# A change to a kernel

A Trainium2 kernel in raw Bass. Each change is traced through the code before it is run; then its result is given, and at the end why.

## The inputs

From the reference program:

~~~python
kernel_name = 'mk_macaron_d1_jaxref_r8_b293f8'
~~~

The reference program's inputs, by name, type and shape:

~~~text
L0_attn_x: float32 [2, 2048, 128]
L0_attn_rope_cos: float32 [508, 4]
L0_attn_rope_sin: float32 [508, 4]
L0_attn_wq: float32 [128, 128]
L0_attn_wk: float32 [128, 128]
L0_attn_wv: float32 [128, 128]
L0_attn_wo: float32 [128, 128]
L0_attn_q_norm_w: float32 [8]
L0_attn_k_norm_w: float32 [8]
L0_ffn_gate_w: float32 [8, 128]
L0_ffn_w_gate: float32 [8, 128, 176]
L0_ffn_w_up: float32 [8, 128, 176]
L0_ffn_w_down: float32 [8, 176, 128]
L0_ffn_sw_gate: float32 [128, 176]
L0_ffn_sw_up: float32 [128, 176]
L0_ffn_sw_down: float32 [176, 128]
L0_ffn_shared_gate_w: float32 [1, 128]
~~~

## The kernel

This version passes the check below. Parts that the changes do not touch are left out, as marked.

~~~python
from contextlib import ExitStack
import concourse.bass as bass
from concourse import mybir
F32 = mybir.dt.float32
F32R = mybir.dt.float32r
BF16 = mybir.dt.bfloat16
I32 = mybir.dt.int32
ALU = mybir.AluOpType
ACT = mybir.ActivationFunctionType
AX = mybir.AxisListType
P = 128
D = 128
BATCH, SEQ = 2, 2048
T = BATCH * SEQ
NT = T // P
BLK = 512
NB = T // BLK
TPB = BLK // P
BPS = SEQ // BLK
E = 8
I = 176
# ... lines 22 to 26 left out
HEADS, HD = 16, 8
HD1 = HD + 1
BH = BATCH * HEADS
# ... lines 30 to 36 left out
PRIME = 1
# ... lines 38 to 49 left out
def prime(eng, *sems):
    for s in sems:
        eng.sem_inc(s, PRIME)
def build(nc, x_in, rope_cos, rope_sin, wq, wk, wv, wo, q_norm_w, k_norm_w, gate_w, w_gate, w_up,
# ... lines 54 to 57 left out
    q_rows = nc.dram_tensor("q_rows", (BH, HD, 3, SEQ), BF16).ap()
    k_rows = nc.dram_tensor("k_rows", (BH, HD, 3, SEQ), BF16).ap()
    sum_rows = nc.dram_tensor("sum_rows", (BH, HD1, SEQ), F32).ap()
    inv_rows = nc.dram_tensor("inv_rows", (BH, SEQ), F32).ap()
    comb_rows = [nc.dram_tensor("comb_rows" + tag, (E + 1, T), F32).ap() for tag in ("1", "3")]
    nc.disable_value_cache = True
    with ExitStack() as ctx:
        def sb(name, shape, dt=F32):
            return ctx.enter_context(nc.sbuf_tensor(name, shape, dt))
        def sem(name):
            return ctx.enter_context(nc.semaphore(name))
        ps = ctx.enter_context(nc.psum_tensor("ps", [P, 8, BLK], F32))
# ... lines 70 to 93 left out
        with ExitStack() as weights_ctx:
# ... lines 95 to 99 left out
            norm_phase(nc, sem, "n1", ps, x, stats, xnT, ident, gateT, logits,
                       weights=list(zip(raw_w, (wgate, wup, wdown), w_loaded, W_DMAS)),
                       late=((loaded, 16 * 3),))
        comb_stored = sem("r1_comb_stored")
        routing_phase(nc, sem, "r1", ps, logits, rank, ident, combT, comb_rows[0], comb_stored)
        with ExitStack() as next_ctx:
# ... lines 106 to 108 left out
            expert_phase(nc, sem, "e1", ps, x, xnT, wgate, wup, wdown, comb_rows[0], comb_stored, ident, q_head,
                         stats=stats, beside=nxt)
# ... lines 111 to 114 left out
        with ExitStack() as sums_ctx:
            def kept(name, shape, dt=F32):
                return sums_ctx.enter_context(nc.sbuf_tensor("at_" + name, shape, dt))
            sums_stored = sem("sums_stored")
            late = Late(sem, kept, ps, x, stats, xnT, ident, gateT, logits, rank, combT, comb_rows[1], woT,
                        sum_rows, inv_rows, sums_stored)
            attention_phase(nc, sem, kept, ps, v, identb, q_head, k_head, vals, q_rows, k_rows, qk_loaded,
                            qk_stored, sum_rows, sums_stored, late)
            expert_phase(nc, sem, "e3", ps, x, xnT, wgate, wup, wdown, comb_rows[1], late.comb_stored, ident,
                         q_head + k_head[:1], out_dram=out_dram, beside=late, sums_stored=sums_stored)
def load_phase(nc, sem, sb, g):
    ps, ident, raw_w = g["ps"], g["ident"], g["raw_w"]
# ... lines 127 to 129 left out
    turned = sem("ld_turned")
    copied = sem("ld_copied")
    lows = sem("ld_lows")
    with ExitStack() as tmp:
# ... lines 134 to 190 left out
        def _(pe):
            pe.wait_ge(consts, 16 * 15)
            for i in range(4):
                pe.transpose(ps[:, i, 0:D], raw[:, i, :], ident[:]).then_inc(turned, 1)
            pe.transpose(ps[:, 4, 0:E + 1], raw_gate[:], ident[0:E + 1, 0:E + 1]).then_inc(turned, 1)
            pe.matmul(ps[:, 5, 0:2], dim_rows[:], raw_nw[:], start=True, stop=True).then_inc(turned, 1)
            for i in range(2):
                for n in range(TPB):
                    last = pe.transpose(ps[0:HD // 2, 6 + i, n * P:(n + 1) * P], raw_rope[:, i, n, :], ident[:])
                last.then_inc(turned, 1)
            pe.wait_ge(lows, 4)
            for i in range(2):
                pe.wait_ge(copied, 7 + i)
                pe.matmul(ps[:, i, :], pair_rows[:, i, :], ropeT[:, i, :], start=True, stop=True).then_inc(turned, 1)
        @block.vector
        def _(dve):
# ... lines 207 to 214 left out
            for i in range(BUFS):
                dve.memset(g["vals"][i][:, :, HD:HD1], 1.0)
                dve.memset(g["vals"][i][:, :, HD1:32], 0.0)
# ... lines 218 to 221 left out
            dve.wait_ge(turned, 6)
            small = [(g[w], ps[:, i, 0:D]) for i, w in enumerate(("wqT", "wkT", "wvT"))]
            small.append((g["gateT"], ps[:, 4, 0:E + 1]))
            for parts, made in small:
                dve.tensor_copy(parts[HI][:, 0:made.shape[-1]], made).then_inc(copied, 1)
            dve.tensor_copy(g["woT"][:], ps[:, 3, 0:D]).then_inc(copied, 1)
            dve.tensor_scalar(g["norm_w"][:, 0:1], ps[:, 5, 0:1], float(HD) ** -0.5, None, ALU.mult).then_inc(copied, 1)
            for i in range(2):
                dve.wait_ge(turned, 7 + i)
                dve.tensor_copy(ropeT[:, i, :], ps[0:HD // 2, 6 + i, :]).then_inc(copied, 1)
            dve.wait_ge(copied, 4)
            for parts, made in small:
# ... lines 234 to 237 left out
            for i in range(2):
                dve.wait_ge(turned, 9 + i)
                dve.tensor_copy(g["rope"][:, i, :], ps[:, i, :])
def norm_phase(nc, sem, tag, ps, x, stats, xnT, ident, gateT=None, logits=None,
               weights=(), late=None):
    step = sem(tag + "_step")
    rooted = sem(tag + "_rooted")
    w_rounded = sem(tag + "_w_rounded")
    normed = sem(tag + "_normed")
    turned = sem(tag + "_turned")
# ... lines 248 to 255 left out
    with ExitStack() as tmp:
        def tb(name, shape):
            return tmp.enter_context(nc.sbuf_tensor(f"{tag}_{name}", shape, F32))
        total = tb("total", [P, NT])
        diff = tb("diff", [P, NT])
        within = tb("within", [P, NT])
        mean = tb("mean", [P, NT])
# ... lines 263 to 267 left out
        xn = tb("xn", [P, 2, TPB, D])
# ... lines 269 to 271 left out
        def _(dve):
            even, odd = stats[:, :, 0:3], stats[:, :, 3:6]
            dve.tensor_tensor(total[:], even[:, :, 1], odd[:, :, 1], ALU.add).then_inc(step, 1)
            dve.tensor_tensor(diff[:], even[:, :, 1], odd[:, :, 1], ALU.subtract).then_inc(step, 1)
            dve.tensor_tensor(within[:], even[:, :, 2], odd[:, :, 2], ALU.add).then_inc(step, 1)
            dve.wait_ge(step, 3)
            dve.scalar_tensor_tensor(between[:], diff[:], 0.25, diff[:], ALU.mult, ALU.mult).then_inc(step, 1)
            dve.tensor_scalar(spread[:], within[:], 1.0 / D, LN_EPS, ALU.mult, ALU.add).then_inc(step, 1)
            dve.tensor_scalar(mean[:], total[:], 0.5, None, ALU.mult).then_inc(step, 1)
            dve.wait_ge(step, 6)
            dve.tensor_tensor(var[:], between[:], spread[:], ALU.add).then_inc(step, 1)
            dve.wait_ge(rooted, 1)
            dve.reciprocal(rstd[:], std[:]).then_inc(step, 1)
            dve.wait_ge(step, 8)
            def low(b):
                dve.wait_ge(rounded, b + 1)
                cols = slice(b * BLK, (b + 1) * BLK)
                dve.tensor_tensor(xnT[LO][:, cols], ps[:, TURNED + b % BANKS, :], xnT[HI][:, cols].bitcast(F32),
                                  ALU.subtract).then_inc(rest, 1)
            for b in range(NB):
                if b >= 2:
                    dve.wait_ge(turned, b - 1)
                for j in range(TPB):
                    n = b * TPB + j
                    last = dve.tensor_scalar(xn[:, b % 2, j, :], x[:, n, :], mean[:, n:n + 1], rstd[:, n:n + 1],
                                             ALU.subtract, ALU.mult)
                last.then_inc(normed, 1)
# ... lines 299 to 302 left out
        def _(pe):
# ... lines 304 to 319 left out
            for b in range(NB + 4):
                if b < NB:
                    pe.wait_ge(normed, b + 1)
                    if b >= BANKS:
                        pe.wait_ge(rest, b - BANKS + 1)
                    for j in range(TPB):
                        last = pe.transpose(ps[:, TURNED + b % BANKS, j * P:(j + 1) * P], xn[:, b % 2, j, :], ident[:])
                    last.then_inc(turned, 1)
# ... lines 328 to 332 left out
        def _(act):
            act.wait_ge(step, 7)
            act.activation(std[:], var[:], ACT.Sqrt).then_inc(rooted, 1)
            for b in range(NB + 4):
                if b < NB:
                    act.wait_ge(turned, b + 1)
# ... lines 339 to 356 left out
        def _(pool):
            for i, (raw, parts, _, _) in enumerate(weights):
                pool.wait_ge(w_rounded, i + 1)
                for c in range(0, CH * P, W_PIECE):
                    cols = slice(c, c + W_PIECE)
                    pool.tensor_tensor(flat(parts[LO])[:, cols], raw[:, cols], flat(parts[HI])[:, cols].bitcast(F32),
                                       ALU.subtract)
        if late is not None:
            @block.sync
            def _(sp):
                for one in late:
                    sp.wait_ge(*one)
def routing_phase(nc, sem, tag, ps, logits, rank, ident, combT, comb_rows, comb_stored):
    step = sem(tag + "_step")
# ... lines 371 to 373 left out
    turned = sem(tag + "_turned")
# ... lines 375 to 377 left out
    with ExitStack() as tmp:
# ... lines 379 to 385 left out
        both = tb("both", [P, NT, E])
# ... lines 387 to 393 left out
        def _(dve):
            count = [0]
            def then(ins):
                count[0] += 1
                ins.then_inc(step, 1)
                dve.wait_ge(step, count[0])
# ... lines 400 to 405 left out
            then(dve.tensor_tensor(prob[:], ex[:], wide(top[:, 2, :]), ALU.mult))
            then(dve.tensor_reduce(top[:, 0, :], prob[:], AX.X, ALU.max))
            then(dve.tensor_tensor(key[:], prob[:], wide(top[:, 0, :]), ALU.is_equal))
            then(dve.tensor_tensor(key[:], key[:], rank[:].unsqueeze(1).broadcast_to([P, NT, E]), ALU.mult))
            then(dve.tensor_reduce(top[:, 3, :], key[:], AX.X, ALU.max))
            then(dve.tensor_tensor(first[:], key[:], wide(top[:, 3, :]), ALU.is_equal))
            then(dve.scalar_tensor_tensor(rest[:], first[:], -2.0, prob[:], ALU.mult, ALU.add))
            then(dve.tensor_reduce(top[:, 1, :], rest[:], AX.X, ALU.max))
            then(dve.tensor_tensor(key[:], rest[:], wide(top[:, 1, :]), ALU.is_equal))
            then(dve.tensor_tensor(key[:], key[:], rank[:].unsqueeze(1).broadcast_to([P, NT, E]), ALU.mult))
# ... lines 416 to 420 left out
            then(dve.tensor_tensor(both[:], both[:], prob[:], ALU.mult))
            then(dve.tensor_tensor(comb[:, :, 0:E], both[:], wide(top[:, 5, :]), ALU.mult))
            then(dve.tensor_scalar(ex9[:], ex9[:], 1.0, None, ALU.add))
            dve.reciprocal(comb[:, :, E:NE], ex9[:]).then_inc(split, 1)
            for b in range(1, NB, 2):
                dve.wait_ge(turned, b + 1)
# ... lines 427 to 429 left out
        def _(act):
            act.activation(ex9[:], logits[:, :, E:NE], ACT.Exp, scale=-1.0).then_inc(exped, 1)
            act.wait_ge(shifted, 1)
            act.activation(ex[:], ex[:], ACT.Exp).then_inc(exped, 1)
            for b in range(0, NB, 2):
                act.wait_ge(turned, b + 1)
# ... lines 436 to 438 left out
        def _(pe):
            pe.wait_ge(split, 1)
            for b in range(NB):
# ... lines 442 to 445 left out
                last.then_inc(turned, 1)
        @block.sync
        def _(sp):
            for n in range(NB // 2):
                cols = slice(2 * n * BLK, 2 * (n + 1) * BLK)
# ... lines 451 to 453 left out
def expert_phase(nc, sem, tag, ps, x, xnT, wgate, wup, wdown, comb_rows, comb_stored, ident, room, stats=None,
                 out_dram=None, beside=None, sums_stored=None):
# ... lines 456 to 464 left out
    turned = sem(tag + "_turned")
    added = sem(tag + "_added")
    stored = sem(tag + "_stored")
# ... lines 468 to 476 left out
    with ExitStack() as tmp:
# ... lines 478 to 489 left out
        GATE, UP, Y, YT = 0, 1, 6, 7
        UPS, DRAIN = 4, 13
        SIDE = (UP + 4, YT)
# ... lines 493 to 496 left out
        def _(pe):
            def up(n):
                blk, c = divmod(n, CH)
                cols, tokens = slice(c * P, (c + 1) * P), slice(blk * BLK, (blk + 1) * BLK)
# ... lines 501 to 514 left out
                for m, (wp, xp) in enumerate(PASSES):
                    last = pe.matmul(ps[:, UP + n % UPS, :], wup[wp][:, cols], xnT[xp][:, tokens],
                                     start=(m == 0), stop=(m == len(PASSES) - 1))
                last.then_inc(upped, 1)
            def down(n):
                blk, c = divmod(n, CH)
                pe.wait_ge(hidden_ready, n + 1)
                if c == 0:
                    pe.wait_ge(summed_kept, blk + PRIME)
                for m, (wp, hp) in enumerate(PASSES):
                    last = pe.matmul(ps[:, Y, :], wdown[wp][0:rows[c], c, :], hidden[hp][n % HIDDENS][0:rows[c], :],
                                     start=(c == 0 and m == 0), stop=(c == CH - 1 and m == len(PASSES) - 1))
                last.then_inc(downed, 1)
            for s in range(N + DOWN_AFTER + DRAIN):
                if s < N:
# ... lines 530 to 536 stand in the diff
                    pe.wait_ge(added, blk + PRIME)
                    beside.leave_bank(pe, blk)
                    for j in range(TPB):
                        tr = pe.transpose(ps[:, YT, j * P:(j + 1) * P], yT[:, j * P:(j + 1) * P], ident[:])
                    tr.then_inc(turned, 1)
        @block.scalar
        def _(act):
            def gate(n):
                r = rows[n % CH]
                act.wait_ge(gated, n + 1)
                if n >= 2:
                    act.wait_ge(weighted, n - 1)
                act.activation(silu[0:r, n % 2, :], ps[0:r, gate_bank(n), :], ACT.Silu).then_inc(silued, 1)
            def high(n):
                r = rows[n % CH]
# ... lines 552 to 556 left out
            for s in range(N + DOWN_AFTER + DRAIN):
                if s < N:
                    gate(s)
                beside.beside_act(act, s, SIDE)
# ... lines 561 to 567 left out
        def _(pool):
            for n in range(N):
# ... lines 570 to 574 left out
                pool.tensor_tensor(part[0:r, n % 2, :], silu[0:r, n % 2, :], cw[0:r, n % CW, :],
                                   ALU.mult).then_inc(weighted, 1)
                beside.beside_pool(pool, n)
        @block.vector
        def _(dve):
            def multiply(n):
# ... lines 581 to 586 left out
                dve.tensor_tensor(ps[0:rows[c], UP + n % UPS, :], part[0:rows[c], n % 2, :], up,
                                  ALU.mult).then_inc(product, 1)
# ... lines 589 to 593 left out
            prime(dve, added)
            for s in range(N + DOWN_AFTER + DRAIN):
# ... lines 596 to 600 left out
                if c == CH - 1 and 0 <= blk < NB:
                    dve.wait_ge(turned, blk + 1)
                    tiles = x[:, blk * TPB:(blk + 1) * TPB, :].rearrange("p n d -> p (n d)")
                    dve.scalar_tensor_tensor(tiles, ps[:, YT, :], 0.5, tiles, ALU.mult, ALU.add).then_inc(added, 1)
                blk, j = divmod(s - DOWN_AFTER - 1 - CH, CH)
                if stats is not None and j < TPB and 0 <= blk < NB:
                    if j == 0:
                        dve.wait_ge(added, blk + 1 + PRIME)
                    dve.bn_stats(stats[:, blk * TPB + j, :], x[:, blk * TPB + j, :]).then_inc(beside.counted, 1)
                beside.beside_dve(dve, s, SIDE)
        @block.sync
        def _(sp):
# ... lines 613 to 617 left out
            def store(blk):
                sp.wait_ge(added, blk + 1 + PRIME)
                sp.dma_start(out_dram[:, blk * TPB:(blk + 1) * TPB, :],
                             x[:, blk * TPB:(blk + 1) * TPB, :]).then_inc(stored, 16)
            if sums_stored is None:
# ... lines 623 to 625 left out
            for n in range(NB * CH):
                if n >= CW:
                    sp.wait_ge(weighted, n - CW + 1)
                if sums_stored is not None:
                    beside.beside_sp(sp, n)
# ... lines 631 to 637 left out
            if out_dram is not None:
                sp.wait_ge(stored, 16 * NB)
def qkv_phase(nc, sem, ps, xnT, weights, norm_w, head_mean, swap, rope, ident, v, q_rows, k_rows,
              q_head, k_head, qk_loaded, stored):
# ... lines 642 to 652 left out
    normed = sem("qk_normed")
# ... lines 654 to 671 left out
    with ExitStack() as tmp:
# ... lines 673 to 684 left out
        def _(pe):
            def project(m):
                cols = ORDER[m] * BLK
                for i in range(2):
                    if m >= 2:
                        pe.wait_ge(normed, 2 * (m - 2) + i + 1)
# ... lines 691 to 694 left out
            def project_v(m):
                if m >= 1:
                    pe.wait_ge(v_kept, m)
                for j in range(TPB):
                    tokens = slice(ORDER[m] * BLK + j * P, ORDER[m] * BLK + (j + 1) * P)
# ... lines 700 to 703 left out
            def mean(m):
# ... lines 705 to 722 left out
            def exchange(m):
                for i in range(2):
                    pe.wait_ge(normed, 2 * m + i + 1)
# ... lines 726 to 731 left out
            for m in range(NB):
                mean(m)
# ... lines 734 to 742 left out
        def _(act):
# ... lines 744 to 756 left out
            for m in range(NB):
# ... lines 758 to 760 left out
                act.activation(root[:], ps[:, MEAN, 0:FACTORS], ACT.Sqrt, bias=eps[:]).then_inc(rooted, 1)
# ... lines 762 to 775 left out
                for i in range(2):
                    act.wait_ge(roped if m < len(turned_blocks) else normed, 2 * m + i + 1)
                    if m >= PARTS:
                        act.wait_ge(stored[m % PARTS], 16 * 2 * (m // PARTS))
                    act.activation(parts[:, m % PARTS, i, 0, :], qn[:, m % 2, i, :], ACT.Copy).then_inc(part0, 1)
        @block.vector
        def _(dve):
# ... lines 783 to 792 left out
            for m in range(NB):
# ... lines 794 to 800 left out
                for i in range(2):
                    dve.wait_ge(spread_kept, 2 * m + i + 1)
                    dve.scalar_tensor_tensor(qn[:, par, i, :], ps[:, QK + 2 * par + i, :], norm_w[:, i:i + 1],
                                             rstd[:, par, i, :], ALU.mult, ALU.mult).then_inc(normed, 1)
                if m < len(turned_blocks):
                    for i in range(2):
                        dve.wait_ge(normed, 2 * m + i + 1)
                        dve.tensor_tensor(left[:, m % PARTS, i, :], qn[:, par, i, :], rope[:, 0, :], ALU.mult).then_inc(cosed, 1)
                    for i in range(2):
                        dve.wait_ge(swapped, 2 * m + i + 1)
                        dve.tensor_tensor(rstd[:, par, i, :], ps[:, SWAP, :], rope[:, 1, :], ALU.mult).then_inc(sined, 1)
# ... lines 812 to 825 left out
        def _(sp):
            for m in range(NB):
                b, n = divmod(ORDER[m], BPS)
                for i, rows in enumerate((q_rows, k_rows)):
                    sp.wait_ge(part2, 2 * m + i + 1)
                    heads = rows[b * HEADS:(b + 1) * HEADS, :, :, n * BLK:(n + 1) * BLK]
                    sp.dma_start(heads.rearrange("h d j t -> (h d) j t"), parts[:, m % PARTS, i, :, :]).then_inc(stored[m % PARTS], 16)
                if m == FIRST_DONE:
                    for i in range(PARTS):
                        sp.wait_ge(stored[i], 16 * 2 * len(range(i, m + 1, PARTS)))
# ... lines 836 to 840 left out
def load_head(sp, q, k, q_rows, k_rows, loaded):
    for base in (HALF, 0):
        for part in range(3):
            first = PAIRS.index((part, 0))
            times = 3 - part
            rows = slice(base + first * HD, base + (first + times) * HD)
# ... lines 847 to 849 left out
SUM_DMAS = BPS
# ... lines 851 to 853 left out
GROUPS = ((0, HEADS, 8), (HEADS, BH - LAST_HEADS, 8), (BH - LAST_HEADS, BH, 32))
DEN_COLS = (slice(0, 256), slice(256, 512), slice(512, 576))
assert all((b - a) * m <= P and SEQ // m == c.stop - c.start for (a, b, m), c in zip(GROUPS, DEN_COLS))
def attention_phase(nc, sem, kept, ps, v, identb, q, k, vals, q_rows, k_rows, qk_loaded, qk_stored,
                    sum_rows, sums_stored, late):
    UNITS = 2 * BH
# ... lines 860 to 884 left out
    sums_kept = sem("at_sums_kept")
    def turned_at(u):
        return 0 if u == 0 else 1 + (u - 1) * ENTRIES + CHUNKS * (TURN + 1)
    def entry(t, c):
        u, g = divmod(t, KT)
        return 1 + u * ENTRIES + g * CHUNKS + c + (1 if g > TURN and u < UNITS - 1 else 0)
    def head_done(h):
        return (h + 1) * 2 * KT + PRIME
    with ExitStack() as tmp:
        mx = [kept(f"mx{i}", [P, TILES, 2]) for i in range(BUFS)]
        neg = [kept(f"neg{i}", [P, TILES]) for i in range(BUFS)]
        res = kept("res", [P, TILES])
        zero = kept("zero", [P, TILES])
        mparts = [kept(f"mparts{i}", [P, MR, TILES], BF16) for i in range(BUFS)]
        mrows = kept("mrows", [MR * TILES, P], BF16)
        sums = kept("sums", [P, BLK])
# ... lines 901 to 909 stand in the diff
                head = v[:].rearrange("p b h t d -> p (b h) t d")[:, h, :, :]
                pool.tensor_copy(vals[h % BUFS][:, :, 0:HD], head).then_inc(values_placed, 1)
            def split(u):
                i, at = u % BUFS, u * VSTEPS
                pool.wait_ge(max_found, u + 1)
                if u >= BUFS:
                    pool.wait_ge(scored, turned_at(u - BUFS) + 1)
                pool.tensor_tensor(mparts[i][:, 0, :], neg[i][:], zero[:], ALU.add).then_inc(max_split, 1)
                pool.wait_ge(max_split, at + 1)
                pool.tensor_tensor(res[:], neg[i][:], mparts[i][:, 0, :], ALU.subtract).then_inc(max_split, 1)
                pool.wait_ge(max_split, at + 2)
                pool.tensor_tensor(mparts[i][:, 1, :], res[:], zero[:], ALU.add).then_inc(max_split, 1)
                pool.wait_ge(max_split, at + 3)
                pool.tensor_tensor(mparts[i][:, 2, :], res[:], mparts[i][:, 1, :], ALU.subtract).then_inc(max_split, 1)
            late.set_exponent(pool)
            pool.memset(zero[:], 0.0).then_inc(max_zeroed, 1)
            for h in range(BUFS):
                place(h)
            pool.wait_ge(max_zeroed, 1)
            for u in range(UNITS):
                split(u)
                h, half = divmod(u, 2)
                if half == 0 and h >= 2 and h - 2 + BUFS < BH:
                    pool.wait_ge(weighed, head_done(h - 2))
                    place(h - 2 + BUFS)
# ... lines 935 to 949 stand in the diff
                load_head(sp, q[i], k[i], q_rows[h], k_rows[h], qk_loaded[i])
            prime(sp, sums_stored)
            for h in range(1, BUFS):
                load(h)
            for i in range(len(qk_stored)):
                sp.wait_ge(qk_stored[i], 16 * 2 * len(range(i, NB, len(qk_stored))))
            place_maxima(0)
            for h in range(BH):
                if h >= 1:
                    store_sums(h - 1)
                place_maxima(2 * h + 1)
                if h >= 1 and h - 1 + BUFS < BH:
                    sp.wait_ge(weighed, head_done(h - 1))
                    load(h - 1 + BUFS)
                if h < BH - 1:
# ... lines 965 to 971 stand in the diff
                if t >= PROBS:
                    act.wait_ge(weighed, t - PROBS + 1 + PRIME)
                for c in range(CHUNKS):
                    n = entry(t, c)
                    act.wait_ge(scored, n + 1)
                    act.activation(prob[:, t % PROBS, c, :], ps[:, S + n % SRING, :], ACT.Exp).then_inc(exped, 1)
            def keep_sums(h):
                act.wait_ge(weighed, head_done(h))
                act.wait_ge(sums_stored, 16 * SUM_DMAS * h + PRIME)
                act.activation(sums[:], ps[:, O, :], ACT.Copy).then_inc(sums_kept, 1)
            def keep_maxima(u):
                n = turned_at(u)
                act.wait_ge(scored, n + 1)
                if u:
                    act.wait_ge(max_placed, 16 * u)
                act.activation(mrows[:], ps[0:MR * TILES, S + n % SRING, 0:P], ACT.Copy).then_inc(exped, 1)
            prime(act, sums_kept)
            keep_maxima(0)
            for t in range(STEPS):
                u, g = divmod(t, KT)
                exps(t)
                if g == TURN and u < UNITS - 1:
                    keep_maxima(u + 1)
                late.tail_act(act, t - TAIL_FROM, M)
                if t >= 2 * KT and t % (2 * KT) == WEIGH_AFTER - 1:
# ... lines 997 to 1003 stand in the diff
        @block.tensor
        def _(pe):
            def maxima(r, one):
                u, j = divmod(r, PAIRS_OF_UNIT)
                h, half = divmod(u, 2)
                if one == 0 and r % (2 * PAIRS_OF_UNIT) == 0:
                    pe.wait_ge(qk_loaded[h % BUFS], 16 * LOAD_DMAS * (h // BUFS + 1))
                if one == 0 and r >= MRING:
                    pe.wait_ge(max_reduced, r - MRING + 1)
                tile, c = half * TILES + j // 2, 2 * (j % 2) + one
                made = pe.matmul(ps[:, M + 2 * (r % MRING) + one, :], q[h % BUFS][HALF:HALF + KR, tile * P:(tile + 1) * P],
                                 k[h % BUFS][HALF:HALF + KR, c * BLK:(c + 1) * BLK], start=True, stop=True)
                if one:
                    made.then_inc(max_scored, 1)
# ... lines 1018 to 1020 left out
            def turn_maxima(u):
# ... lines 1022 to 1024 left out
                pe.matmul(ps[0:MR * TILES, S + n % SRING, 0:P], mparts[u % BUFS][:].rearrange("p a t -> p (a t)"), identb[:],
                          start=True, stop=True).then_inc(scored, 1)
            def scores(t, c):
# ... lines 1028 to 1033 left out
                pe.matmul(ps[:, S + n % SRING, :], k[h % BUFS][0:KS, g * P:(g + 1) * P],
                          q[h % BUFS][0:KS, at:at + BLK], start=True, stop=True).then_inc(scored, 1)
            def weigh(t):
# ... lines 1037 to 1039 left out
                if g == 0 and half == 0:
                    pe.wait_ge(values_placed, h + 1)
                    pe.wait_ge(sums_kept, h + PRIME)
# ... lines 1043 to 1053 left out
            for t in range(STEPS + WEIGH_AFTER):
# ... lines 1055 to 1064 left out
                late.tail_pe(pe, t - TAIL_FROM, M, max_reduced, STEPS)
            for t in range(STEPS + WEIGH_AFTER, TAIL_FROM + late.TAIL):
                late.tail_pe(pe, t - TAIL_FROM, M, max_reduced, STEPS)
        @block.vector
        def _(dve):
# ... lines 1070 to 1083 left out
            for r in range(STEPS):
                reduce(r)
                if r >= PAIRS_OF_UNIT and r % PAIRS_OF_UNIT == 1:
                    find(r // PAIRS_OF_UNIT - 1)
                late.attention_dve(dve, r, PAIRS_OF_UNIT)
            find(UNITS - 1)
            dve.wait_ge(values_placed, BH)
            late.tail_dve(dve, M)
class Late:
    def __init__(self, sem, kept, ps, x, stats, xnT, ident, gateT, logits, rank, combT, comb_rows, woT,
                 sum_rows, inv_rows, sums_stored):
        self.ps, self.x, self.stats, self.xnT, self.ident = ps, x, stats, xnT, ident
        self.gateT, self.logits, self.rank, self.comb_rows = gateT, logits, rank, comb_rows
        self.woT, self.sum_rows, self.inv_rows, self.sums_stored = woT, sum_rows, inv_rows, sums_stored
        self.o_loaded = [sem(f"lt_o_loaded{g}") for g in range(len(GROUPS))]
# ... lines 1099 to 1104 stand in the diff
        self.added = sem("lt_added")
        self.counted = sem("lt_counted")
        self.step = sem("lt_step")
        self.exponent_set = sem("lt_exponent_set")
        self.powered = sem("lt_powered")
        self.normed = sem("lt_normed")
        self.turned = sem("lt_turned")
        self.high = sem("lt_high")
        self.low = sem("lt_low")
        self.scored = sem("lt_scored")
        self.scored_kept = sem("lt_scored_kept")
        self.back = sem("lt_back")
        self.logits_kept = sem("lt_logits_kept")
        self.chained = sem("lt_chained")
        self.shifted = sem("lt_shifted")
# ... lines 1120 to 1128 left out
        self.xn = kept("xn", [P, 2, TPB, D])
        self.small = kept("small", [P, 9, NT])
        self.exponent = kept("exponent", [P, 2 * TPB])
        self.scoresT = kept("scoresT", [E + 1, 2, BLK])
        self.ex9 = kept("ex9", [P, NH, 1])
        self.wide = kept("wide", [P, 6, NH, E])
        self.top = kept("top", [P, 6, NH])
        self.comb = kept("comb", [P, NH, E + 1])
        self.combT = kept("combT", [COMB_TILES * (E + 1), COMB_DMAS, P])
        self.count = 0
    def tiles(self, b):
        return slice(b * NT // BATCH, (b + 1) * NT // BATCH)
    def sums_of(self, blk):
        return self.xnT[HI][:, blk * BLK:(blk + 1) * BLK].bitcast(F32)
    def factors_of(self, blk):
        return self.xnT[LO][:, blk * BLK:(blk + 1) * BLK].bitcast(F32)
    def rows(self, part, g):
        a, b, _ = GROUPS[g]
# ... lines 1147 to 1160 stand in the diff
        rows = slice(0, (b - a) * m)
        dve.wait_ge(self.den_loaded[g], 16)
        dve.reciprocal(self.inv[rows, DEN_COLS[g]], self.den[rows, DEN_COLS[g]]).then_inc(self.inverted, 1)
    def store_inverse(self, sp, g):
        a, b, m = GROUPS[g]
        sp.wait_ge(self.inverted, g + 1)
        sp.dma_start(self.inv_rows[a:b, :].rearrange("h (m t) -> (h m) t", m=m),
                     self.inv[0:(b - a) * m, DEN_COLS[g]]).then_inc(self.inv_stored[g], 16)
    def load_inverse(self, sp, g):
        a, b, _ = GROUPS[g]
        sp.wait_ge(self.inv_stored[g], 16)
        sp.dma_start(self.rows(LO, g), self.inv_rows[a:b, :].bitcast(I32).unsqueeze(1).broadcast_to([b - a, HD, SEQ])).then_inc(self.inv_loaded[g], 16)
    def divide(self, pool, blk):
        for g in ((0,), (1, 2))[blk // BPS]:
            pool.wait_ge(self.o_loaded[g], 16)
# ... lines 1176 to 1178 left out
        pool.tensor_tensor(self.oT[:, blk % BPS, :], self.sums_of(blk), self.factors_of(blk), ALU.mult).then_inc(self.divided, 1)
    def project(self, pe, blk, bank, ring):
        pe.wait_ge(self.divided, blk + 1)
        if blk >= ring:
            pe.wait_ge(self.added, blk - ring + 1)
# ... lines 1184 to 1187 left out
    def add(self, dve, blk, bank):
        dve.wait_ge(self.projected, blk + 1)
        tiles = self.x[:, blk * TPB:(blk + 1) * TPB, :].rearrange("p n d -> p (n d)")
        dve.tensor_tensor(tiles, self.ps[:, bank, :], tiles, ALU.add).then_inc(self.added, 1)
        dve.wait_ge(self.added, blk + 1)
        for j in range(blk * TPB, (blk + 1) * TPB):
            last = dve.bn_stats(self.stats[:, j, :], self.x[:, j, :])
        last.then_inc(self.counted, 1)
    def vary(self, dve, k):
        t = slice(2 * k * TPB, 2 * (k + 1) * TPB)
        total, diff, within, mean, between, spread, var, _, _ = [self.small[:, i, t] for i in range(9)]
        even, odd = self.stats[:, t, 0:3], self.stats[:, t, 3:6]
        dve.wait_ge(self.counted, 2 * (k + 1))
        dve.tensor_tensor(total, even[:, :, 1], odd[:, :, 1], ALU.add).then_inc(self.step, 1)
        dve.tensor_tensor(diff, even[:, :, 1], odd[:, :, 1], ALU.subtract).then_inc(self.step, 1)
        dve.tensor_tensor(within, even[:, :, 2], odd[:, :, 2], ALU.add).then_inc(self.step, 1)
# ... lines 1204 to 1210 stand in the diff
        pool.memset(self.exponent[:], -0.5).then_inc(self.exponent_set, 1)
    def power(self, pool, k):
        t = slice(2 * k * TPB, 2 * (k + 1) * TPB)
        if k == 0:
# ... lines 1215 to 1220 stand in the diff
        if blk >= 2:
            dve.wait_ge(self.turned, blk - 1)
        for j in range(TPB):
            n = blk * TPB + j
            last = dve.tensor_scalar(self.xn[:, blk % 2, j, :], self.x[:, n, :], self.small[:, 3, n:n + 1],
                                     self.small[:, 8, n:n + 1], ALU.subtract, ALU.mult)
        last.then_inc(self.normed, 1)
    def turn(self, pe, blk, bank, ring):
        pe.wait_ge(self.normed, blk + 1)
        if blk >= ring:
            pe.wait_ge(self.logits_kept, blk - ring + 1)
        for j in range(TPB):
            last = pe.transpose(self.ps[:, bank, j * P:(j + 1) * P], self.xn[:, blk % 2, j, :], self.ident[:])
        last.then_inc(self.turned, 1)
    def keep_high(self, act, blk, bank):
        act.wait_ge(self.turned, blk + 1)
        act.activation(self.xnT[HI][:, blk * BLK:(blk + 1) * BLK], self.ps[:, bank, :], ACT.Copy).then_inc(self.high, 1)
    def keep_low(self, dve, blk, bank):
        cols = slice(blk * BLK, (blk + 1) * BLK)
# ... lines 1240 to 1265 left out
    def exps_shared(self, act, b):
        act.wait_ge(self.logits_kept, (b + 1) * BPS)
        act.activation(self.ex9[:], self.logits[:, self.tiles(b), E:E + 1], ACT.Exp, scale=-1.0).then_inc(self.exped, 1)
# ... lines 1269 to 1275 left out
    def route(self, dve, b, stage):
        NE, NH = E + 1, NT // BATCH
        ex, prob, key, first, both, rest = [self.wide[:, i, :, :] for i in range(6)]
# ... lines 1279 to 1291 left out
        elif stage == 2:
            self.then(dve, dve.tensor_tensor(prob, ex, wide(top[:, 2, :]), ALU.mult))
            self.then(dve, dve.tensor_reduce(top[:, 0, :], prob, AX.X, ALU.max))
        elif stage == 3:
            self.then(dve, dve.tensor_tensor(key, prob, wide(top[:, 0, :]), ALU.is_equal))
            self.then(dve, dve.tensor_tensor(key, key, rank, ALU.mult))
        elif stage == 4:
            self.then(dve, dve.tensor_reduce(top[:, 3, :], key, AX.X, ALU.max))
            self.then(dve, dve.tensor_tensor(first, key, wide(top[:, 3, :]), ALU.is_equal))
            self.then(dve, dve.scalar_tensor_tensor(rest, first, -2.0, prob, ALU.mult, ALU.add))
        elif stage == 5:
            self.then(dve, dve.tensor_reduce(top[:, 1, :], rest, AX.X, ALU.max))
            self.then(dve, dve.tensor_tensor(key, rest, wide(top[:, 1, :]), ALU.is_equal))
            self.then(dve, dve.tensor_tensor(key, key, rank, ALU.mult))
# ... lines 1306 to 1311 left out
        elif stage == 8:
            self.then(dve, dve.reciprocal(top[:, 5, :], top[:, 4, :]))
            self.then(dve, dve.tensor_tensor(both, both, prob, ALU.mult))
        else:
            if b:
                dve.wait_ge(self.comb_turned, b)
            self.then(dve, dve.tensor_tensor(comb[:, :, 0:E], both, wide(top[:, 5, :]), ALU.mult))
# ... lines 1319 to 1342 left out
            self.store_inverse(sp, 0)
        if h == 24:
            self.load_inverse(sp, 0)
        if h == 28:
            self.load_sums(sp, 1)
            self.load_rows(sp, 1)
        if h == 29:
            self.store_inverse(sp, 1)
        if h == 30:
            self.load_inverse(sp, 1)
    def attention_dve(self, dve, r, pairs):
        if r == 43 * pairs + 8:
            self.invert(dve, 0)
        if r == 60 * pairs + 8:
            self.invert(dve, 1)
# ... lines 1358 to 1364 stand in the diff
    TAIL = TAIL_COMB + 1
    def tail_pe(self, pe, at, M, max_reduced, steps):
        for blk in range(BPS):
            if at == self.PROJECTS[blk]:
                pe.wait_ge(max_reduced, steps - 1 if blk < 2 else steps)
                self.project(pe, blk, M + blk, BPS)
            if at == self.TAIL_TURNS[blk]:
                self.turn(pe, blk, M + blk, BPS)
            if at == self.TAIL_SCORES[blk]:
                self.score(pe, blk, M + blk)
            if at == self.TAIL_SCORES[blk] + 2:
                self.turn_back(pe, blk, M + blk)
        if at == self.TAIL_COMB:
            self.turn_comb(pe, 0, M)
    def tail_act(self, act, at, M):
        for blk in range(BPS):
# ... lines 1381 to 1390 left out
    def tail_dve(self, dve, M):
        for blk in range(BPS):
# ... lines 1393 to 1395 left out
        self.normalize(dve, 0)
        self.normalize(dve, 1)
        self.normalize(dve, 2)
        self.keep_low(dve, 0, M)
        self.normalize(dve, 3)
        for blk in range(1, BPS):
            self.keep_low(dve, blk, M + blk)
        for stage in range(10):
            self.route(dve, 0, stage)
        self.keep_comb(dve, 0, M)
    SIDE_DIVIDES = (8, 10, 12, 14)
    SIDE_PROJECTS = (10, 12, 14, 16)
    PROJECT_BANKS = (0, 1, 0, 0)
    SIDE_VARIED = (13, 17)
    SIDE_NORMS = (17, 18, 22, 23)
    TURNS = (19, 20, 24, 25)
    SIDE_COMB = 42
    def leave_bank(self, pe, blk):
        if blk == 0:
            pe.wait_ge(self.added, BPS + 2)
        elif blk == 1:
            pe.wait_ge(self.logits_kept, NB)
# ... lines 1418 to 1432 stand in the diff
                if i >= 2:
# ... lines 1434 to 1439 stand in the diff
            if n == self.TURNS[i] + 4:
                self.turn_back(pe, blk, S[i % 2])
        if n == self.SIDE_COMB:
            self.turn_comb(pe, 1, S[0])
    def beside_pool(self, pool, n):
        for i in range(BPS):
            if n == self.SIDE_DIVIDES[i]:
                self.divide(pool, BPS + i)
# ... lines 1448 to 1456 stand in the diff
                self.keep_scores(act, blk, S[i % 2])
            if n == self.TURNS[i] + 4:
                self.keep_logits(act, blk, S[i % 2])
        if n == 32:
# ... lines 1461 to 1474 stand in the diff
            if n == self.SIDE_VARIED[i]:
                self.vary(dve, 2 + i)
        if n == 30:
            self.route(dve, 1, 0)
        if 32 <= n < 41:
            self.route(dve, 1, n - 31)
        if n == self.SIDE_COMB:
            self.keep_comb(dve, 1, S[0])
class Next:
    GROUPS = ((0, 4), (4, 6), (6, 8))
    VARIED = (61, 87, 113)
    ROOTED = (63, 89, 114)
    NORMED = (64, 67, 70, 73, 90, 93, 114, 115)
    TURNED = (66, 69, 72, 75, 92, 95, 115, 116)
    BANK = (0, 0, 0, 0, 0, 0, 0, 1)
    def __init__(self, sem, kept, ps, x, stats, xnT, ident):
        self.ps, self.x, self.stats, self.xnT, self.ident = ps, x, stats, xnT, ident
        self.counted = sem("nx_counted")
        self.step = sem("nx_step")
        self.rooted = sem("nx_rooted")
        self.normed = sem("nx_normed")
        self.turned = sem("nx_turned")
        self.high = sem("nx_high")
        self.low = sem("nx_low")
        self.small = kept("small", [P, 9, NT])
        self.xn = kept("xn", [P, 2, TPB, D])
# ... lines 1501 to 1504 left out
    def vary(self, dve, k):
        a, b = self.GROUPS[k]
        t = slice(a * TPB, b * TPB)
        total, diff, within, mean, between, spread, var, _, _ = [self.small[:, i, t] for i in range(9)]
        even, odd = self.stats[:, t, 0:3], self.stats[:, t, 3:6]
        dve.wait_ge(self.counted, b * TPB)
        dve.tensor_tensor(total, even[:, :, 1], odd[:, :, 1], ALU.add).then_inc(self.step, 1)
        dve.tensor_tensor(diff, even[:, :, 1], odd[:, :, 1], ALU.subtract).then_inc(self.step, 1)
        dve.tensor_tensor(within, even[:, :, 2], odd[:, :, 2], ALU.add).then_inc(self.step, 1)
        dve.wait_ge(self.step, 7 * k + 3)
        dve.scalar_tensor_tensor(between, diff, 0.25, diff, ALU.mult, ALU.mult).then_inc(self.step, 1)
        dve.tensor_scalar(spread, within, 1.0 / D, LN_EPS, ALU.mult, ALU.add).then_inc(self.step, 1)
        dve.tensor_scalar(mean, total, 0.5, None, ALU.mult).then_inc(self.step, 1)
        dve.wait_ge(self.step, 7 * k + 6)
        dve.tensor_tensor(var, between, spread, ALU.add).then_inc(self.step, 1)
    def root(self, act, k):
        t = slice(self.GROUPS[k][0] * TPB, self.GROUPS[k][1] * TPB)
        act.wait_ge(self.step, 7 * (k + 1))
        act.activation(self.small[:, 7, t], self.small[:, 6, t], ACT.Sqrt).then_inc(self.rooted, 1)
    def invert(self, dve, k):
        t = slice(self.GROUPS[k][0] * TPB, self.GROUPS[k][1] * TPB)
        dve.wait_ge(self.rooted, 2 * k + 1)
        dve.reciprocal(self.small[:, 8, t], self.small[:, 7, t]).then_inc(self.rooted, 1)
        dve.wait_ge(self.rooted, 2 * k + 2)
    def normalize(self, dve, blk):
        if blk >= 2:
            dve.wait_ge(self.turned, blk - 1)
        for j in range(TPB):
            n = blk * TPB + j
            last = dve.tensor_scalar(self.xn[:, blk % 2, j, :], self.x[:, n, :], self.small[:, 3, n:n + 1],
                                     self.small[:, 8, n:n + 1], ALU.subtract, ALU.mult)
        last.then_inc(self.normed, 1)
    def turn(self, pe, blk, bank):
        pe.wait_ge(self.normed, blk + 1)
        if blk >= 1:
            pe.wait_ge(self.low, blk if blk < NB - 1 else blk - 1)
        for j in range(TPB):
            last = pe.transpose(self.ps[:, bank, j * P:(j + 1) * P], self.xn[:, blk % 2, j, :], self.ident[:])
        last.then_inc(self.turned, 1)
    def keep_high(self, act, blk, bank):
        act.wait_ge(self.turned, blk + 1)
        act.activation(self.xnT[HI][:, blk * BLK:(blk + 1) * BLK], self.ps[:, bank, :], ACT.Copy).then_inc(self.high, 1)
    def keep_low(self, dve, blk, bank):
        cols = slice(blk * BLK, (blk + 1) * BLK)
# ... lines 1549 to 1555 stand in the diff
    def beside_act(self, act, n, S):
        for k in range(len(self.GROUPS)):
            if n == self.ROOTED[k]:
                self.root(act, k)
        for blk in range(NB):
            if n == self.TURNED[blk] + 1:
                self.keep_high(act, blk, S[self.BANK[blk]])
    def beside_dve(self, dve, n, S):
        for k in range(len(self.GROUPS)):
            if n == self.VARIED[k]:
                self.vary(dve, k)
            if n == self.ROOTED[k]:
                self.invert(dve, k)
        for blk in range(NB):
            if n == self.NORMED[blk]:
                self.normalize(dve, blk)
            if n == self.TURNED[blk] + 1:
                self.keep_low(dve, blk, S[self.BANK[blk]])
# ... lines 1574 to 1614 left out
~~~

## The check

Each version is built for the chip and then run in the instruction-level simulator with its race detector on. The run must end, and the outputs must be finite and agree with the reference within bounds. A version can fail by a data race, a semaphore race, a deadlock, NaN or inf, wrong values, a read of memory that it has not written, or a refusal by the build. The simulator fills memory that was never written with NaN and refuses most reads of bytes that still belong to an earlier tile.

## Change 1, to the kernel above

~~~diff
--- before.py
+++ after.py
@@ -530,7 +530,7 @@
                     up(s)
                 if DOWN_AFTER <= s < N + DOWN_AFTER:
                     down(s - DOWN_AFTER)
-                beside.beside_pe(pe, s, SIDE)
+                beside.beside_pe(pe, s, SIDE, added)
                 blk, c = divmod(s - DOWN_AFTER - 1, CH)
                 if c == CH - 1 and 0 <= blk < NB:
                     pe.wait_ge(summed_kept, blk + 1 + PRIME)
@@ -901,9 +901,9 @@
         prob = tmp.enter_context(nc.sbuf_tensor("at_prob", [P, PROBS, CHUNKS, BLK], F32))
         block = tmp.enter_context(nc.Block())
         S, M, O = 0, SRING, SRING + 2 * MRING
-        def store_group(queue, h, j):
+        def store_group(queue, h, j, stored=sums_stored):
             halves = sum_rows[h].rearrange("d (a j t) -> j d a t", a=2, j=4)
-            queue.dma_start(halves[j], sums[32 * j:32 * j + HD1, :].rearrange("d (a t) -> d a t", a=2)).then_inc(sums_stored, 16)
+            queue.dma_start(halves[j], sums[32 * j:32 * j + HD1, :].rearrange("d (a t) -> d a t", a=2)).then_inc(stored, 16)
         @block.gpsimd
         def _(pool):
             def place(h):
@@ -935,15 +935,18 @@
                 late.attention_pool(pool, u)
             for k in range(2):
                 late.power(pool, k)
+            pool.wait_ge(sums_kept, BH + PRIME)
+            for j in (2, 3):
+                store_group(pool, BH - 1, j, late.last_stored)
         @block.sync
         def _(sp):
             def place_maxima(u):
                 h, half = divmod(u, 2)
                 sp.wait_ge(exped, turned_at(u) + 1)
                 sp.dma_start(q[h % BUFS][MROW:MROW + MR, half * SEQ // 2:(half + 1) * SEQ // 2], mrows[:]).then_inc(max_placed, 16)
-            def store_sums(h, groups=range(4)):
+            def store_sums(h):
                 sp.wait_ge(sums_kept, h + 1 + PRIME)
-                for j in groups:
+                for j in range(4):
                     store_group(sp, h, j)
             def load(h):
                 i = h % BUFS
@@ -965,7 +968,6 @@
                     place_maxima(2 * h + 2)
                 late.attention_sp(sp, h)
             late.store_comb(sp, 0)
-            store_sums(BH - 1, (0, 1))
         @block.scalar
         def _(act):
             def exps(t):
@@ -997,7 +999,7 @@
                     keep_sums(t // (2 * KT) - 1)
             keep_sums(BH - 1)
             act.wait_ge(sums_kept, BH + PRIME)
-            for j in (2, 3):
+            for j in (0, 1):
                 store_group(act, BH - 1, j)
             for t in range(STEPS, TAIL_FROM + late.TAIL):
                 late.tail_act(act, t - TAIL_FROM, M)
@@ -1099,6 +1101,7 @@
         self.den_loaded = [sem(f"lt_den_loaded{g}") for g in range(len(GROUPS))]
         self.inv_stored = [sem(f"lt_inv_stored{g}") for g in range(len(GROUPS))]
         self.inv_loaded = [sem(f"lt_inv_loaded{g}") for g in range(len(GROUPS))]
+        self.last_stored = sem("lt_last_stored")
         self.inverted = sem("lt_inverted")
         self.divided = sem("lt_divided")
         self.projected = sem("lt_projected")
@@ -1147,14 +1150,20 @@
         batch = a // HEADS
         return self.xnT[part][(a - batch * HEADS) * HD:(b - batch * HEADS) * HD,
                               batch * SEQ:(batch + 1) * SEQ].bitcast(I32)
+    def wait_sums(self, sp, heads):
+        if heads < BH:
+            sp.wait_ge(self.sums_stored, 16 * SUM_DMAS * heads + PRIME)
+        else:
+            sp.wait_ge(self.sums_stored, 16 * (SUM_DMAS * BH - 2) + PRIME)
+            sp.wait_ge(self.last_stored, 16 * 2)
     def load_sums(self, sp, g):
         a, b, m = GROUPS[g]
-        sp.wait_ge(self.sums_stored, 16 * SUM_DMAS * b + PRIME)
+        self.wait_sums(sp, b)
         sp.dma_start(self.den[0:(b - a) * m, DEN_COLS[g]],
                      self.sum_rows[a:b, HD, :].rearrange("h (m t) -> h m t", m=m)).then_inc(self.den_loaded[g], 16)
     def load_rows(self, sp, g):
         a, b, _ = GROUPS[g]
-        sp.wait_ge(self.sums_stored, 16 * SUM_DMAS * b + PRIME)
+        self.wait_sums(sp, b)
         sp.dma_start(self.rows(HI, g), self.sum_rows[a:b, 0:HD, :].bitcast(I32)).then_inc(self.o_loaded[g], 16)
     def invert(self, dve, g):
         a, b, m = GROUPS[g]
@@ -1204,7 +1213,7 @@
         dve.wait_ge(self.step, 7 * k + 3)
         dve.scalar_tensor_tensor(between, diff, 0.25, diff, ALU.mult, ALU.mult).then_inc(self.step, 1)
         dve.tensor_scalar(spread, within, 1.0 / D, LN_EPS, ALU.mult, ALU.add).then_inc(self.step, 1)
-        dve.tensor_scalar(mean, total, 0.5, None, ALU.mult).then_inc(self.step, 1)
+        dve.tensor_scalar(mean, total, 0.5 if k < 2 else -0.5, None, ALU.mult).then_inc(self.step, 1)
         dve.wait_ge(self.step, 7 * k + 6)
         dve.tensor_tensor(var, between, spread, ALU.add).then_inc(self.step, 1)
     def set_exponent(self, pool):
@@ -1215,6 +1224,18 @@
             pool.wait_ge(self.exponent_set, 1)
         pool.wait_ge(self.step, 7 * (k + 1))
         pool.tensor_tensor(self.small[:, 8, t], self.small[:, 6, t], self.exponent[:], ALU.pow).then_inc(self.powered, 1)
+    def shift(self, pool, k):
+        t = slice(2 * k * TPB, 2 * (k + 1) * TPB)
+        pool.wait_ge(self.powered, 2 * k - 1)
+        pool.tensor_tensor(self.small[:, 7, t], self.small[:, 3, t], self.small[:, 8, t], ALU.mult).then_inc(self.powered, 1)
+    def normalize_side(self, act, blk):
+        act.wait_ge(self.powered, 2 * (blk // 2))
+        act.wait_ge(self.turned, blk - 1)
+        for j in range(TPB):
+            n = blk * TPB + j
+            last = act.activation(self.xn[:, blk % 2, j, :], self.x[:, n, :], ACT.Identity,
+                                  bias=self.small[:, 7, n:n + 1], scale=self.small[:, 8, n:n + 1])
+        last.then_inc(self.normed, 1)
     def normalize(self, dve, blk):
         if blk % 2 == 0:
             dve.wait_ge(self.powered, blk // 2 + 1)
@@ -1358,7 +1379,7 @@
     def attention_pool(self, pool, u):
         if 52 <= u < 52 + BPS:
             self.divide(pool, u - 52)
-    PROJECTS = (1, 2, 3, 4)
+    PROJECTS = (0, 1, 2, 3)
     TAIL_TURNS = (9, 10, 11, 12)
     TAIL_SCORES = (13, 14, 15, 16)
     TAIL_COMB = 28
@@ -1418,15 +1439,15 @@
     def beside_sp(self, sp, n):
         if n == 2:
             self.load_sums(sp, 2)
-        if n == 8:
+        if n == 3:
             self.load_rows(sp, 2)
-        if n == 9:
+        if n == 5:
             self.store_inverse(sp, 2)
-        if n == 11:
+        if n == 6:
             self.load_inverse(sp, 2)
         if n == BPS * CH - 1:
             self.store_comb(sp, 1)
-    def beside_pe(self, pe, n, S):
+    def beside_pe(self, pe, n, S, added):
         for i in range(BPS):
             blk = BPS + i
             if n == self.SIDE_PROJECTS[i]:
@@ -1434,6 +1455,8 @@
                     pe.wait_ge(self.added, blk - (0 if i == 3 else 1))
                 self.project(pe, blk, S[self.PROJECT_BANKS[i]], BPS)
             if n == self.TURNS[i]:
+                if i == 1:
+                    pe.wait_ge(added, 1 + PRIME)
                 self.turn(pe, blk, S[i % 2], 2)
             if n == self.TURNS[i] + 3:
                 self.score(pe, blk, S[i % 2])
@@ -1448,9 +1471,12 @@
         for i in range(2):
             if n == self.SIDE_VARIED[i] + 2:
                 self.power(pool, 2 + i)
+                self.shift(pool, 2 + i)
     def beside_act(self, act, n, S):
         for i in range(BPS):
             blk = BPS + i
+            if n == self.SIDE_NORMS[i]:
+                self.normalize_side(act, blk)
             if n == self.TURNS[i] + 1:
                 self.keep_high(act, blk, S[i % 2])
             if n == self.TURNS[i] + 3:
@@ -1461,14 +1487,12 @@
             self.exps_shared(act, 1)
             self.exps(act, 1)
     def beside_dve(self, dve, n, S):
-        if n == 3:
+        if n == 0:
             self.invert(dve, 2)
         for i in range(BPS):
             blk = BPS + i
             if n == self.SIDE_PROJECTS[i]:
                 self.add(dve, blk, S[self.PROJECT_BANKS[i]])
-            if n == self.SIDE_NORMS[i]:
-                self.normalize(dve, blk)
             if n == self.TURNS[i] + 1:
                 self.keep_low(dve, blk, S[i % 2])
         for i in range(2):
@@ -1549,7 +1573,7 @@
         dve.wait_ge(self.high, blk + 1)
         dve.tensor_tensor(self.xnT[LO][:, cols], self.ps[:, bank, :], self.xnT[HI][:, cols].bitcast(F32),
                           ALU.subtract).then_inc(self.low, 1)
-    def beside_pe(self, pe, n, S):
+    def beside_pe(self, pe, n, S, added):
         for blk in range(NB):
             if n == self.TURNED[blk]:
                 self.turn(pe, blk, S[self.BANK[blk]])
~~~

### Trace

1. The diff in order.
- Expert PE: passes `added` to `beside_pe`.
- `store_group`: selectable semaphore. The pool stores groups 2,3 of head 31 on `last_stored`, ACT stores 0,1, and SP stores none of head 31.
- `Late.__init__`: one new semaphore.
- `wait_sums`: replaces two waits.
- `vary`: negates `small[:,3]` for k=2,3.
- `shift` (pool) and `normalize_side` (ACT): touch `small[:,7]`, `xn`, `powered`, `normed`.
- `PROJECTS`: one step earlier.
- `beside_sp`: events at 3, 5, 6.
- `beside_pe`: an `added` wait before `turn(5)`.
- `beside_pool`, `beside_act`, `beside_dve`: shift after power, normalize on ACT, `invert(2)` at s=0.
- `Next.beside_pe`: signature only.

2. Sum counts. SP runs `store_sums(h-1)` for h=1..31, so heads 0..30 give 31*4=124 DMAs. ACT adds two on `sums_stored`, ending at 16*126+1. `wait_sums` with b=32 asks for `16 * (SUM_DMAS * BH - 2) + PRIME` = 16*126+1, and `last_stored` 32. Both totals are full totals, so no partial DMA can satisfy them. Earlier heads cannot mix with later ones: `keep_sums(h)` waits for 16*4*h+1 before overwriting `sums`.

3. Pool store. `pool.wait_ge(sums_kept, BH + PRIME)` orders the DMA after ACT's copy of head 31. Source and destination are both F32, so no cast is needed. Could the pool be stuck in `power(1)` before it? That needs DVE's tail, which needs `divided` from pool units 52..55, already issued. The reader is SP in e3, so no cycle forms. ACT's own stores follow its `sums_kept` wait.

4. `PROJECTS` at 0..3. Blocks 0,1 use M, M+1 after `max_reduced` STEPS-1; blocks 2,3 use M+2, M+3 after STEPS. With rings of two banks, pair STEPS-2 uses the first two and pair STEPS-1 the last two, so the banks are free. The remaining question is whether PE has issued those maxima before at=0. `TAIL_FROM` and the maxima schedule are left out. Scores of a unit need that unit's maxima first, and a unit has 16 pairs, so maxima run at least a unit ahead. Nothing printed contradicts the move.

5. e3 step sizes. Nine sets of 176 rows (E plus the shared one) give 1584/128, so CH=13 and N=104. `Next.VARIED` agrees: group 0 is counted at DOWN_AFTER+1+52+3 and must be at most 61, so DOWN_AFTER is at most 5. `leave_bank(1)` waits for all logits at PE step DOWN_AFTER+26, while `turn_back(7)` is issued at 29, so DOWN_AFTER is at least 3.

6. SP early events. `invert(2)` at DVE s=0 waits for `den_loaded[2]`, issued by SP at n=2. SP at n=2 needs at most an early `weighted` count, whose pool product depends on ACT's silu and not on DVE for the first two pieces. SP at n=5 waits `inverted` 3, supplied by DVE s=0; n=6 waits `inv_stored`. The pool's `divide(4)` at n=8 then has its loads. No cycle.

7. Mean and shift. `var` is formed from `between` and `spread`, so the negated mean does not enter it. `shift` gives 7 = (-mean)*rstd; ACT computes rstd*x + that, which equals (x-mean)*rstd. Counts of `powered`: tail 1,2; power(2)=3, shift(2)=4, power(3)=5, shift(3)=6. The waits 2k-1 = 3,5 and 2*(blk//2) = 4,6 match. Row 7 is unnamed in `vary`, and nothing printed in `Late` holds other data there. An ACTIVATE takes scale and bias as per-partition operands, as the Trainium skill's ScalarE page says.

8. `xn` and `x`. Blocks 4..7 wait `turned` 3..6, so the slot's prior block has been transposed. `x` is final: `powered` follows `step`, `counted` and `added`. Does e3's own DVE add overwrite `x` of block 4 before ACT reads it? That add waits for e3's `turned` 5, which PE reaches only after `turn(4)` waited `normed` 5 from ACT. Closed. `normed` goes from four DVE increments to ACT increments; ACT's are ordered after DVE's tail through `step` 21.

9. Progress. ACT s=17 waits for pool n=15, which waits for `vary(2)` at DVE s=13; that needs PE project 5 at s=12 and pool divide at n=10. ACT s=22 needs pool n=19 and DVE s=17. Each is at an earlier step than its waiter.

10. `pe.wait_ge(added, 1 + PRIME)` at PE s=20. e3's transpose of block 0 stands at PE s=DOWN_AFTER+13, at most 18, so it is issued before. DVE's matching add comes no later than step DOWN_AFTER+14, where `bn_stats` would wait for it, at most 19. No deadlock, and the wait protects bank 7 (YT) from DVE's read.

11. Bank 5, `S[0]`, in `turn(4)` at PE s=19. Its previous reader is `add(7)`, at the end of DVE step 16. Formerly `normed` 5 came from DVE at step 17, after that add. Now `normed` 5 implies `vary(2)` at step 13, but not that add. `logits_kept` 3 is old, and `project(7)` waited only for `added` 7. So no explicit `added` 8 stands before this write.

12. Other PE waits by s=19. `down(19-DOWN_AFTER)` waits `hidden_ready`: `down(16)` for DOWN_AFTER=3, `down(15)` for 4. `up(19)` reuses the UP bank of 15, which DVE's in-place product occupies until its split is consumed. If DVE forms the low part two pieces behind, piece 15 falls in step 17, after `add(7)` in DVE queue order, and the read is ordered. With a lag of one it falls at the start of step 16 and `down(16)` alone would cover it. The lines giving this lag and `up`'s wait are left out. Four UP banks and an intervening ACT copy make the larger lag natural, but this is not proved.

13. Later banks. `turn(6)` and `turn(7)` wait `logits_kept` 5 and 6, after the previous tenants. `turn(5)` is covered by step 10.

14. Forecast: sums, semaphores, sign and scheduling all close. The riskiest new access is `turn(4)` into bank 5 against `add(7)`, closed only through `hidden_ready` and the UP bank reuse. A data race there is the main alternative; a pass is the likelier result.

Verdict before the run: it passes the check (chance of passing: 60 in 100).

### Result

The version failed with a data race.

~~~text
PsumBankConflict: PSUM bank conflict (core 0): PE WRITE(ps) and the earlier DVE READ(ps) both use PSUM bank 5, partitions 0-31, and nothing orders them: the earlier instruction is DVE instruction #1743 and engine PE is only synchronized with DVE instructions through #1742.
Prior Instruction I-29359 : DVE TensorTensor wait:S[lt_projected]>=8 out=[dt.float32@x_set+3584:[[4096, 128], [1, 512]]] in=[dt.float32@ps_set+2560:[[4096, 128], [1, 512]], dt.float32@x_set+3584:[[4096, 128], [1, 512]]] op=AluOpType.add  update:S[lt_added]++1
Current Instruction I-26992 :  PE Matmult wait:S[lt_logits_kept]>=3 out=[dt.float32@ps_set+2560:[[4096, 128], [1, 128]]] in=[dt.float32@ident_set:[[128, 128], [1, 128]], dt.float32@at_xn_set:[[1024, 128], [1, 128]]] start_tensor_calc=True stop_tensor_calc=True is_transpose=True tile_size=(128, 128) tile_position=(0, 0) 
~~~

## Trying a fix

Step 11 found this. The PE write behind `lt_logits_kept` >=3 is `turn(4)`; the DVE read behind `lt_projected` >=8, instruction #1743, is `add(7)`; both use bank 5. PE must wait for the eighth `self.added` itself, at `turn(4)`, leaving normalization on ACT.

~~~diff
--- before.py
+++ after.py
@@ -1456,4 +1456,6 @@
                 self.project(pe, blk, S[self.PROJECT_BANKS[i]], BPS)
             if n == self.TURNS[i]:
+                if i == 0:
+                    pe.wait_ge(self.added, NB)
                 if i == 1:
                     pe.wait_ge(added, 1 + PRIME)
~~~

`self.added` rises once per block, so NB counts `add(7)`, the last reader of bank 5 before `turn(4)`. PE waits at step 19 for DVE step 16, whose `project(7)` PE issued at step 16, so a deadlock is unlikely. Bank 7 already has its wait on `added`, and later turns wait for `logits_kept`. A second fault hidden later in the phase, in the moved normalization, is the remaining risk. Chance of passing: 88 in 100.

The patched version passed the check.

The run confirms that the added wait closes the race and ends within the check; the patched version was not run on a chip. It cures the fault: `turn(4)` can no longer overlap `add(7)`, and no part of the change is lost. "PE must wait" for the eighth `self.added` "itself" is too strong: the same wait on ACT in `normalize_side(4)` would reach PE through `normed` 5.

## Why change 1 failed

The rule is the message's: a PE write must be ordered after an earlier DVE read of the same bank in the same partitions. Before the change DVE's queue supplied that order, since `normalize(4)` stood behind `add(7)`.

On hardware the race could give wrong results (not run). The Trainium skill's PSUM page says TensorE writing while VectorE reads one bank and quadrant raises `PSUM_COLLISION`, with wrong data read.

The trace in hindsight. Step 11 had the fault exactly: "no explicit `added` 8 stands before this write". Step 12 then let it go on a guess, that `hidden_ready` or the reuse of an UP bank orders the read because "Four UP banks and an intervening ACT copy make the larger lag natural", while stating "this is not proved". It also worked only two values of DOWN_AFTER, 3 and 4, though step 5 allowed 5, where `down(14)` is the newest at step 19.

Step 14's "closed only through `hidden_ready` and the UP bank reuse" therefore states as settled what step 12 had left unproved, and it is false: the message shows that no wait PE had taken covered `add(7)`.

The printed code sufficed to rank the race first, though not to prove it: the wait in `up`, the lag of DVE and the value of DOWN_AFTER stand in left-out lines, and the message settled it. Change 1 deletes DVE's `self.normalize(dve, blk)`, and the one `self.added` wait near it in `beside_pe`, `blk - (0 if i == 3 else 1)`, gives 7 for block 7, never 8. The new `added` wait for `i == 1` stands behind `turn(4)` in PE's queue, so it cannot cover that write. The trace named no second fault, and the patched version showed none.

To carry over. When a producer moves to another engine, list the reads and writes its old queue position ordered as well as the data it produced. For each PSUM bank written after its semaphore, find what orders the write after the last access by another engine to the same partitions, and do not accept an incidental wait for other work unless its count and the queue order prove it.
